# A change to a kernel

A Trainium2 kernel in raw Bass. Each change is traced through the code before it is run; then its result is given, and at the end why.

## The kernel

This version passes the check below.

~~~python
from contextlib import ExitStack
import concourse.bass as bass
from concourse import mybir
F32 = mybir.dt.float32
I32 = mybir.dt.int32
ALU = mybir.AluOpType
ACT = mybir.ActivationFunctionType
AX_X = mybir.AxisListType.X
P = 128
RING = 4
BIG = float(1 << 20)
LN_EPS = 1e-5
BN_EPS = 1e-5
class Turn:
    def __init__(self, eng, i, j, shift=0, known=None):
        self.eng, self.i, self.j, self.shift, self.known = eng, i, j, shift, {} if known is None else known
        if isinstance(i, int):
            self.i, self.shift = i + shift, 0
    def back(self, n):
        at = self.j - n
        return Turn(self.eng, self.i, at % RING, self.shift + at // RING, self.known)
    def within(self, turns):
        return not isinstance(self.i, int) or 0 <= RING * self.i + self.j < turns
    def exists(self):
        return not isinstance(self.i, int) or self.i >= 0
    def is_number(self, k):
        return isinstance(self.i, int) and RING * self.i + self.j == k
    def linear(self, scale, add):
        if isinstance(self.i, int):
            return scale * self.i + add
        if (scale, add) not in self.known:
            self.known[scale, add] = self.eng.snap(self.i * scale + add)
        return self.known[scale, add]
    def count(self, unit):
        return self.linear(unit, unit * (self.shift + 1))
    def count_all(self, unit, short=0):
        return self.linear(unit * RING, unit * (RING * self.shift + self.j + 1) - short)
    def at(self, step):
        return self.linear(step * RING, step * (RING * self.shift + self.j))
def wait_turn(eng, semaphore, turn, unit=1, short=0):
    if turn.exists():
        eng.wait_ge(semaphore, turn.count_all(unit, short))
def wait_slot(eng, semaphores, turn, count):
    if turn.exists():
        eng.wait_ge(semaphores[turn.j], turn.count(16 * count))
def run_turns(eng, body, looped, turns):
    for j in range(RING):
        body(Turn(eng, 0, j))
    with eng.Fori(1, looped // RING) as i:
        known = {}
        for j in range(RING):
            body(Turn(eng, i, j, known=known))
    for k in range(looped // RING * RING, turns):
        body(Turn(eng, k // RING, k % RING))
def gnn_layer(nc, x, src, dst, edge_attr, w_filter, b_filter, g_filter, be_filter,
              w_core, b_core, g_core, be_core, out):
    N, D = x.shape
    E = edge_attr.shape[0]
    G = 4
    C = 2 * D
    EDGE_COLS = -(-E // P)
    TURNS = EDGE_COLS // G
    DUP = P * EDGE_COLS - E
    NODE_ROWS = N // P
    REST = N - P * NODE_ROWS
    R = -(-NODE_ROWS // (TURNS - 3))
    NODE_TURNS = -(-NODE_ROWS // R)
    R_LAST = NODE_ROWS - R * (NODE_TURNS - 1)
    assert D == 64 and C == P and EDGE_COLS % G == 0 and TURNS % RING == 1 and DUP < EDGE_COLS
    assert 0 < REST <= P
    PA = (P - 1) // 16 * 16
    CHUNKS = TURNS + 1
    x_rows = x[0:P * NODE_ROWS, :].rearrange("(p r) d -> p r d", p=P)
    out_rows = out[0:P * NODE_ROWS, :].rearrange("(p r) d -> p r d", p=P)
    edge_rows = edge_attr[0:(P - 1) * EDGE_COLS, :].rearrange("(p t) d -> p t d", p=P - 1)
    edge_last = edge_attr[E - EDGE_COLS:E, :].rearrange("(p t) d -> p t d", p=1)
    ctx = ExitStack()
    with ctx:
        def sb(name, shape, dt=F32):
            return ctx.enter_context(nc.sbuf_tensor(name, shape, dt))
        def sem(name):
            return ctx.enter_context(nc.semaphore(name))
        def sems(name):
            return [sem(f"{name}{j}") for j in range(RING)]
        ident = sb("ident", [P, P])
        lower = sb("lower", [P, P])
        ones = sb("ones", [P, P])
        w_cat = sb("w_cat", [P, 2 * D])
        w_edge = sb("w_edge", [P, D])
        wt_nodes = sb("wt_nodes", [P, C])
        wt_edge = sb("wt_edge", [D, C])
        bias = sb("bias", [P, 1])
        gamma = sb("gamma", [P, 1])
        beta = sb("beta", [P, 1])
        ln_eps = sb("ln_eps", [P, 1])
        idx = sb("idx", [P, 2, EDGE_COLS + RING * G], I32)
        gather_idx = sb("gather_idx", [P, RING, 2, G], I32)
        dst_once = sb("dst_once", [P, EDGE_COLS], I32)
        dst_next = sb("dst_next", [P, EDGE_COLS], I32)
        same = sb("same", [P, EDGE_COLS])
        falls = sb("falls", [P, EDGE_COLS])
        dst_f = sb("dst_f", [P, EDGE_COLS])
        goes_now = sb("goes_now", [P, RING, G])
        run_idx = sb("run_idx", [P, EDGE_COLS], I32)
        goes_on = sb("goes_on", [P, EDGE_COLS])
        nfalls = sb("nfalls", [P, 1])
        is_sorted = sb("is_sorted", [P, 1])
        unsorted = sb("unsorted", [P, 1], I32)
        pre = sb("pre", [P, TURNS * G * P])
        nodes = sb("nodes", [P, RING, R, D])
        node_y = sb("node_y", [P, RING, R, D])
        node_sq = sb("node_sq", [P, R, D])
        node_sum = sb("node_sum", [P, R])
        node_var = sb("node_var", [P, 2, R])
        node_ln = sb("node_ln", [P, R])
        node_v = sb("node_v", [P, 2, R])
        node_root = sb("node_root", [P, 2, R])
        newton = sb("newton", [P, 2, R])
        node_rstd = sb("node_rstd", [P, R])
        ends = sb("ends", [P, RING, G, 2, D])
        edge = sb("edge", [P, RING, G, D])
        mean_of = sb("mean_of", [P, P])
        centre_of = sb("centre_of", [P, P])
        ends_t = sb("ends_t", [P, 2, G * P])
        edge_t = sb("edge_t", [D, RING, G * P])
        ends_sq = sb("ends_sq", [P, G * P])
        ends_ln = sb("ends_ln", [P, G * P])
        ends_rstd = sb("ends_rstd", [P, 2, G * P])
        ends_h = sb("ends_h", [P, 2, G * P])
        stats = sb("stats", [P, CHUNKS, 6])
        rest = sb("rest", [P, 6, D])
        rest_c = sb("rest_c", [P, 8])
        moments = sb("moments", [P, 2])
        bn = sb("bn", [P, 8])
        bn_root, root_gamma, neg_mean, bn_scale, bn_shift = (bn[:, k:k + 1] for k in (1, 4, 5, 6, 7))
        an = ends_t
        logs = ends_rstd[:].rearrange("p b (t c) -> p b t c", t=G)
        exps = ends_sq[:].rearrange("p (t c) -> p t c", t=G)
        spare = ends_h[:].rearrange("p b (t n d) -> p n b t d", t=G, n=2)
        gate = spare[:, 0]
        c_abs = spare[:, 1, 0]
        signal = sb("signal", [P, G, D])
        msg = sb("msg", [P, G, D])
        run = sb("run", [P, RING, G, D])
        scatter_idx = sb("scatter_idx", [P, RING, G], I32)
        key = sb("key", [P, 1])
        keys = sb("keys", [P, P])
        equal = sb("equal", [P, P])
        earlier = sb("earlier", [P, P])
        repeats = sb("repeats", [P, 2])
        once_idx = sb("once_idx", [P, 1], I32)
        part = sb("part", [P, D])
        total = sb("total", [P, D])
        def banks(name, shape):
            return [ctx.enter_context(nc.psum_tensor(f"{name}{b}", shape, F32)) for b in range(2)]
        turned_ps = banks("turned_ps", [P, G * P])
        centred_ps = banks("centred_ps", [P, G * P])
        pre_ps = banks("pre_ps", [P, G * P])
        edge_ps = ctx.enter_context(nc.psum_tensor("edge_ps", [P, G * P], F32))
        var_ps = ctx.enter_context(nc.psum_tensor("var_ps", [P, G * P], F32))
        w_ps, k_ps = centred_ps
        idx_loaded = sem("idx_loaded")
        const_loaded = sem("const_loaded")
        const_made = sem("const_made")
        act_waited = sem("act_waited")
        pe_waited = sem("pe_waited")
        waited = sem("waited")
        mean_cleared = sem("mean_cleared")
        pads_set = sem("pads_set")
        w_turned = sem("w_turned")
        w_ready = sem("w_ready")
        rest_loaded = sem("rest_loaded")
        rest_stored = sem("rest_stored")
        rest_var = sem("rest_var")
        rest_ready = sem("rest_ready")
        rest_ln = sem("rest_ln")
        rest_rstd = sem("rest_rstd")
        link = sem("link")
        bn_ready = sem("bn_ready")
        falls_ready = sem("falls_ready")
        falls_summed = sem("falls_summed")
        runs_ready = sem("runs_ready")
        idx_staged = sem("idx_staged")
        gathered = sems("gathered")
        nodes_loaded = sems("nodes_loaded")
        edges_loaded = sems("edges_loaded")
        node_summed = sem("node_summed")
        node_centred = sem("node_centred")
        node_squared = sem("node_squared")
        node_var_ready = sem("node_var_ready")
        node_ln_ready = sem("node_ln_ready")
        node_root_ready = sem("node_root_ready")
        newton_1 = sem("newton_1")
        newton_2 = sem("newton_2")
        node_rstd_ready = sem("node_rstd_ready")
        node_h_ready = sem("node_h_ready")
        y_ready = sem("y_ready")
        y_stored = sems("y_stored")
        centre_ready = sem("centre_ready")
        edge_turned = sem("edge_turned")
        turned = sem("turned")
        ends_copied = sem("ends_copied")
        edge_copied = sem("edge_copied")
        centred = sem("centred")
        squared = sem("squared")
        var_done = sem("var_done")
        ln_ready = sem("ln_ready")
        rstd_ready = sem("rstd_ready")
        h_ready = sem("h_ready")
        multiplied = sem("multiplied")
        pre_copied = sem("pre_copied")
        counted = sem("counted")
        bn_var = sem("bn_var")
        bn_ln = sem("bn_ln")
        bn_rstd = sem("bn_rstd")
        affine_done = sem("affine_done")
        act_turned = sem("act_turned")
        gate_exp = sem("gate_exp")
        abs_done = sem("abs_done")
        core_exp = sem("core_exp")
        log_done = sem("log_done")
        gate_ready = sem("gate_ready")
        signal_ready = sem("signal_ready")
        msg_ready = sem("msg_ready")
        run_step = sem("run_step")
        sidx_staged = sem("sidx_staged")
        goes_staged = sem("goes_staged")
        scattered = sems("scattered")
        run_kept = sem("run_kept")
        def combine_sems(name):
            return {s: sem(f"{name}_{s}") for s in
                    ("key", "keys", "turned", "equal", "earlier", "counted", "flagged", "idx", "part", "summed",
                     "total", "added")}
        tail = combine_sems("tail")
        each = combine_sems("each")
        block = ctx.enter_context(nc.Block())
        LOOPED = NODE_TURNS - 1
        LAST = TURNS - 1
        CONST_LOADED = 16 * (4 + 6 + 6)
        IDX_LOADED = 16 * 6
        CONST_MADE = 9
        @block.sync
        def _(sp):
            for k, table in enumerate((dst, src)):
                rows = table[0:(P - 1) * EDGE_COLS].rearrange("(p t) -> p t", p=P - 1)
                sp.dma_start(idx[0:PA, k, 0:EDGE_COLS], rows[0:PA, :]).then_inc(idx_loaded, 16)
                sp.dma_start(idx[PA:P - 1, k, 0:EDGE_COLS], rows[PA:P - 1, :]).then_inc(idx_loaded, 16)
                sp.dma_start(idx[P - 1:P, k, 0:EDGE_COLS],
                             table[E - EDGE_COLS:E].rearrange("(p t) -> p t", p=1)).then_inc(idx_loaded, 16)
            def loads(t):
                if t.within(NODE_TURNS):
                    rows = R_LAST if t.is_number(NODE_TURNS - 1) else R
                    wait_turn(sp, y_ready, t.back(RING))
                    sp.dma_start(nodes[:, t.j, 0:rows, :], x_rows[:, bass.ds(t.at(R), rows), :]).then_inc(
                        nodes_loaded[t.j], 16)
                if t.within(TURNS):
                    wait_turn(sp, edge_turned, t.back(RING))
                    for d, s in ((edge[0:PA], edge_rows[0:PA]), (edge[PA:P - 1], edge_rows[PA:P - 1]),
                                 (edge[P - 1:P], edge_last)):
                        sp.dma_start(d[:, t.j, :, :], s[:, bass.ds(t.at(G), G), :]).then_inc(edges_loaded[t.j], 16)
            def store(t):
                if not t.within(NODE_TURNS):
                    return
                rows = R_LAST if t.is_number(NODE_TURNS - 1) else R
                wait_turn(sp, y_ready, t)
                sp.dma_start(out_rows[:, bass.ds(t.at(R), rows), :], node_y[:, t.j, 0:rows, :]).then_inc(
                    y_stored[t.j], 16)
            def turn(t):
                store(t.back(RING))
                loads(t)
                if t.is_number(1):
                    small_loads()
            def small_loads():
                sp.dma_start(rest[0:REST, 0, :], x[P * NODE_ROWS:N, :]).then_inc(rest_loaded, 16)
                for w, at in ((w_filter, 0), (w_core, D)):
                    sp.dma_start(w_cat[at:at + D, :], w[:, 0:2 * D]).then_inc(const_loaded, 16)
                    sp.dma_start(w_edge[at:at + D, :], w[:, 2 * D:3 * D]).then_inc(const_loaded, 16)
                for col, filt, core in ((bias, b_filter, b_core), (gamma, g_filter, g_core),
                                        (beta, be_filter, be_core)):
                    for v, at in ((filt, 0), (core, D)):
                        sp.dma_start(col[at:at + D, :], v.rearrange("(d o) -> d o", o=1)).then_inc(const_loaded, 16)
                sp.wait_ge(pads_set, 3)
                rows = dst[0:(P - 1) * EDGE_COLS].rearrange("(p t) -> p t", p=P - 1)
                after = dst[1:(P - 1) * EDGE_COLS + 1].rearrange("(p t) -> p t", p=P - 1)
                for d, s in ((dst_once, rows), (dst_next, after)):
                    sp.dma_start(d[0:PA, :], s[0:PA, :]).then_inc(const_loaded, 16)
                    sp.dma_start(d[PA:P - 1, :], s[PA:P - 1, :]).then_inc(const_loaded, 16)
                sp.dma_start(dst_once[P - 1:P, DUP:EDGE_COLS],
                             dst[E - EDGE_COLS + DUP:E].rearrange("(p t) -> p t", p=1)).then_inc(const_loaded, 16)
                sp.dma_start(dst_next[P - 1:P, 0:EDGE_COLS - 1],
                             dst[E - EDGE_COLS + 1:E].rearrange("(p t) -> p t", p=1)).then_inc(const_loaded, 16)
            run_turns(sp, turn, LOOPED, TURNS + RING)
            sp.wait_ge(rest_ready, 1)
            sp.dma_start(out[P * NODE_ROWS:N, :], rest[0:REST, 5, :]).then_inc(rest_stored, 16)
        @block.gpsimd
        def _(pool):
            nc.gpsimd.memset(idx[:, :, EDGE_COLS:], 0).then_inc(pads_set, 1)
            nc.gpsimd.memset(dst_once[:], int(BIG)).then_inc(pads_set, 1)
            nc.gpsimd.memset(dst_next[:], int(BIG)).then_inc(pads_set, 1)
            nc.gpsimd.memset(ident[:], 0.0).then_inc(const_made, 1)
            nc.gpsimd.memset(ones[:], 1.0).then_inc(const_made, 1)
            nc.gpsimd.memset(ln_eps[:], LN_EPS).then_inc(const_made, 1)
            nc.gpsimd.memset(goes_on[:, 0:1], 0.0).then_inc(const_made, 1)
            nc.gpsimd.memset(run[:, RING - 1, G - 1, :], 0.0).then_inc(const_made, 1)
            nc.gpsimd.memset(mean_of[:], 0.0).then_inc(mean_cleared, 1)
            pool.wait_ge(mean_cleared, 1)
            for half in range(2):
                part_of = slice(half * D, (half + 1) * D)
                nc.gpsimd.memset(mean_of[part_of, part_of], 1.0 / D).then_inc(const_made, 1)
            pool.wait_ge(const_made, 7)
            nc.gpsimd.affine_select(out=ident[:], in_=ident[:], compare_op=ALU.not_equal, fill=1.0, base=0,
                                    pattern=[[-1, P]], channel_multiplier=1).then_inc(const_made, 1)
            nc.gpsimd.affine_select(out=lower[:], in_=ones[:], compare_op=ALU.is_gt, fill=0.0, base=0,
                                    pattern=[[-1, P]], channel_multiplier=1).then_inc(const_made, 1)
            def gathers(t):
                wait_turn(pool, turned, t.back(RING))
                wait_turn(pool, idx_staged, t)
                pool.sem_inc(waited, 1)
                for tile in range(G):
                    for side in range(2):
                        pool.indirect_dma_start(
                            out=ends[:, t.j, tile, side, :], out_offset=None, in_=x,
                            in_offset=bass.IndirectOffsetOnAxis(ap=gather_idx[:, t.j, side, tile:tile + 1], axis=0),
                        ).then_inc(gathered[t.j], 16)
            run_turns(pool, gathers, TURNS, TURNS)
            end = Turn(pool, TURNS // RING, 0)
            for n in range(RING):
                wait_slot(pool, y_stored, Turn(pool, 0, NODE_TURNS - 1).back(n), 1)
            pool.wait_ge(rest_stored, 16)
            last_row = pool.snap(pool.to_reg(N - 1))
            def add_rows(values, index):
                return pool.indirect_dma_start(
                    out=out, out_offset=bass.IndirectOffsetOnAxis(ap=index, axis=0), in_=values, in_offset=None,
                    bounds_check=last_row, oob_is_err=False, compute_op=ALU.add)
            def scatter(t):
                wait_turn(pool, sidx_staged, t)
                for tile in range(G):
                    if t.is_number(TURNS - 1) and tile == G - 1:
                        continue
                    wait_turn(pool, run_step, t, G, G - 1 - tile)
                    pool.sem_inc(waited, 1)
                    add_rows(run[:, t.j, tile, :], scatter_idx[:, t.j, tile:tile + 1]).then_inc(scattered[t.j], 16)
            run_turns(pool, scatter, TURNS, TURNS)
            for n in range(1, RING):
                wait_slot(pool, scattered, end.back(n), G)
            pool.wait_ge(scattered[end.j], end.count(16 * G) - 16)
            with pool.If(pool.value_load(unsorted[0:1, 0:1], min_val=0, max_val=E)):
                with pool.Fori(0, EDGE_COLS - 1) as t:
                    pool.wait_ge(each["total"], pool.snap(t + 1))
                    pool.wait_ge(each["idx"], pool.snap(t + 1))
                    pool.sem_inc(waited, 1)
                    add_rows(total[:], once_idx[:]).then_inc(each["added"], 16)
                    pool.wait_ge(each["added"], pool.snap(16 * t + 16))
            pool.wait_ge(tail["total"], 1)
            pool.wait_ge(tail["idx"], 1)
            add_rows(total[:], once_idx[:]).then_inc(tail["added"], 16)
            pool.wait_ge(tail["added"], 16)
        @block.scalar
        def _(act):
            def stage_idx(t):
                nc.scalar.copy(gather_idx[:, t.j, :, :], idx[:, :, bass.ds(t.at(G), G)]).then_inc(idx_staged, 1)
            nc.scalar.preload_act_table_set("natural_log_exp_and_others")
            act.wait_ge(idx_loaded, IDX_LOADED)
            act.wait_ge(pads_set, 3)
            for j in range(RING):
                stage_idx(Turn(act, 0, j))
            act.wait_ge(w_turned, 1)
            nc.scalar.copy(wt_nodes[:], w_ps[:, 0:C]).then_inc(w_ready, 1)
            nc.scalar.copy(wt_edge[:], w_ps[0:D, C:2 * C]).then_inc(w_ready, 1)
            act.wait_ge(rest_var, 1)
            act.wait_ge(const_made, CONST_MADE)
            nc.scalar.activation(rest_c[0:REST, 3:4], rest_c[0:REST, 2:3], ACT.Ln, bias=ln_eps[0:REST, :],
                                 scale=1.0 / D).then_inc(rest_ln, 1)
            act.wait_ge(rest_ln, 1)
            nc.scalar.activation(rest_c[0:REST, 4:5], rest_c[0:REST, 3:4], ACT.Exp, scale=-0.5).then_inc(rest_rstd, 1)
            def copy_turned(t):
                if not t.within(TURNS):
                    return
                wait_turn(act, multiplied, t.back(RING))
                wait_turn(act, edge_turned, t)
                nc.scalar.copy(edge_t[:, t.j, :], edge_ps[0:D, :]).then_inc(edge_copied, 1)
                wait_turn(act, centred, t.back(2))
                wait_turn(act, turned, t)
                nc.scalar.copy(ends_t[:, t.j % 2, :], turned_ps[t.j % 2][:]).then_inc(ends_copied, 1)
                if not t.is_number(TURNS - 1):
                    stage_idx(t.back(-RING))
            def root_ends(t):
                if not t.within(TURNS):
                    return
                wait_turn(act, h_ready, t.back(2))
                wait_turn(act, var_done, t)
                nc.scalar.activation(ends_ln[:], var_ps[:], ACT.Ln, bias=ln_eps[:], scale=1.0).then_inc(ln_ready, 1)
                wait_turn(act, ln_ready, t)
                nc.scalar.activation(ends_rstd[:, t.j % 2, :], ends_ln[:], ACT.Exp, scale=-0.5).then_inc(
                    rstd_ready, 1)
            def keep_pre(t):
                if not t.within(TURNS):
                    return
                wait_turn(act, multiplied, t)
                act.wait_ge(const_loaded, CONST_LOADED)
                nc.scalar.activation(pre[:, bass.ds(t.at(G * P), G * P)], pre_ps[t.j % 2][:], ACT.Identity,
                                     bias=bias[:], scale=1.0).then_inc(pre_copied, 1)
            def square_nodes(t):
                if not t.within(NODE_TURNS):
                    return
                wait_turn(act, node_var_ready, t.back(1))
                wait_turn(act, node_centred, t)
                nc.scalar.activation(node_sq[:], node_y[:, t.j], ACT.Square).then_inc(node_squared, 1)
            def square_ends(t):
                if not t.within(TURNS):
                    return
                wait_turn(act, var_done, t.back(1))
                wait_turn(act, centred, t)
                nc.scalar.activation(ends_sq[:], centred_ps[t.j % 2][:], ACT.Square).then_inc(squared, 1)
            def root_nodes(t):
                if not t.within(NODE_TURNS):
                    return
                b = t.j % 2
                wait_turn(act, node_h_ready, t.back(2))
                wait_turn(act, node_var_ready, t)
                nc.scalar.activation(node_ln[:], node_var[:, b, :], ACT.Ln, bias=ln_eps[:], scale=1.0 / D).then_inc(
                    node_ln_ready, 1)
                nc.scalar.activation(node_v[:, b, :], node_var[:, b, :], ACT.Identity, bias=ln_eps[:], scale=1.0 / D)
                wait_turn(act, node_ln_ready, t)
                nc.scalar.activation(node_root[:, b, :], node_ln[:], ACT.Exp, scale=-0.5).then_inc(
                    node_root_ready, 1)
            def turn(t):
                root_ends(t.back(1))
                keep_pre(t.back(2))
                square_nodes(t)
                copy_turned(t)
                square_ends(t)
                root_nodes(t)
            def last_turn(t):
                root_ends(t.back(1))
                keep_pre(t.back(2))
                keep_pre(t.back(1))
                copy_turned(t)
                square_ends(t)
                root_ends(t)
                keep_pre(t)
            run_turns(act, turn, LOOPED, TURNS - 1)
            last_turn(Turn(act, LAST // RING, LAST % RING))
            end = Turn(act, TURNS // RING, 0)
            act.wait_ge(bn_var, 1)
            nc.scalar.activation(bn[:, 0:1], moments[:, 1:2], ACT.Ln, bias=ln_eps[:], scale=1.0).then_inc(bn_ln, 1)
            act.wait_ge(bn_ln, 1)
            nc.scalar.activation(bn_root, bn[:, 0:1], ACT.Exp, scale=-0.5).then_inc(bn_rstd, 1)
            def keep_runs(t):
                if not t.exists():
                    return
                wait_turn(act, run_step, t, G)
                act.sem_inc(act_waited, 1)
                nc.scalar.copy(pre[:, bass.ds(t.at(G * P), G * D)],
                               run[:, t.j, :, :].rearrange("p t d -> p (t d)")).then_inc(run_kept, 1)
            def affine(t):
                wait_turn(act, act_turned, t.back(2))
                nc.scalar.activation(an[:, t.j % 2, :], pre[:, bass.ds(t.at(G * P), G * P)], ACT.Identity,
                                     bias=bn_shift, scale=bn_scale).then_inc(affine_done, 1)
            def exponentials(t):
                b = t.j % 2
                edges = turned_ps[b][:].rearrange("p (t c) -> p t c", t=G)
                wait_turn(act, act_turned, t)
                nc.scalar.activation(c_abs, edges[:, :, D:C], ACT.Abs).then_inc(abs_done, 1)
                wait_turn(act, log_done, t.back(1))
                nc.scalar.activation(exps[:, :, 0:D], edges[:, :, 0:D], ACT.Exp).then_inc(gate_exp, 1)
                wait_turn(act, abs_done, t)
                nc.scalar.activation(exps[:, :, D:C], c_abs, ACT.Exp, scale=-1.0).then_inc(core_exp, 1)
                if not t.is_number(LAST):
                    affine(t.back(-1))
                wait_turn(act, gate_exp, t)
                wait_turn(act, core_exp, t)
                wait_turn(act, signal_ready, t.back(2))
                nc.scalar.activation(logs[:, b], exps[:], ACT.Ln, bias=ones[:, 0:1], scale=1.0).then_inc(log_done, 1)
                wait_turn(act, log_done, t)
                wait_turn(act, msg_ready, t.back(2))
                nc.scalar.activation(gate[:, b], logs[:, b, :, 0:D], ACT.Exp, scale=-1.0).then_inc(gate_ready, 1)
                keep_runs(t.back(1))
            act.wait_ge(bn_ready, 1)
            affine(Turn(act, 0, 0))
            run_turns(act, exponentials, TURNS, TURNS)
            keep_runs(end)
        @block.tensor
        def _(pe):
            def combine(s, n):
                pe.wait_ge(s["keys"], n)
                nc.tensor.transpose(k_ps[:, 0:P], keys[:], ident[:]).then_inc(s["turned"], 1)
                pe.wait_ge(s["equal"], n)
                pe.wait_ge(s["part"], n)
                nc.tensor.matmul(w_ps[:, 0:D], equal[:], part[:], start=True, stop=True).then_inc(s["summed"], 1)
            pe.wait_ge(const_made, CONST_MADE)
            pe.wait_ge(const_loaded, CONST_LOADED)
            nc.tensor.transpose(w_ps[:, 0:C], w_cat[:], ident[:])
            nc.tensor.transpose(w_ps[0:D, C:2 * C], w_edge[:], ident[:]).then_inc(w_turned, 1)
            pe.wait_ge(falls_ready, 1)
            nc.tensor.matmul(k_ps[:, 0:1], ones[:], nfalls[:], start=True, stop=True).then_inc(falls_summed, 1)
            pe.wait_ge(w_ready, 2)
            pe.wait_ge(centre_ready, 1)
            def turn_rows(t):
                if not t.within(TURNS):
                    return
                b = t.j % 2
                wait_turn(pe, edge_copied, t.back(1))
                wait_slot(pe, edges_loaded, t, 3)
                pe.sem_inc(pe_waited, 1)
                for tile in range(G):
                    last = nc.tensor.transpose(edge_ps[0:D, tile * P:(tile + 1) * P], edge[:, t.j, tile, :],
                                               ident[:])
                last.then_inc(edge_turned, 1)
                wait_turn(pe, ends_copied, t.back(2))
                wait_slot(pe, gathered, t, 2 * G)
                for tile in range(G):
                    last = nc.tensor.transpose(turned_ps[b][:, tile * P:(tile + 1) * P],
                                               ends[:, t.j, tile].rearrange("p s d -> p (s d)"), ident[:])
                last.then_inc(turned, 1)
            def centre(t):
                if not t.within(TURNS):
                    return
                wait_turn(pe, h_ready, t.back(2))
                wait_turn(pe, ends_copied, t)
                nc.tensor.matmul(centred_ps[t.j % 2][:], centre_of[:], ends_t[:, t.j % 2, :], start=True,
                                 stop=True).then_inc(centred, 1)
            def variance(t):
                if not t.within(TURNS):
                    return
                wait_turn(pe, ln_ready, t.back(1))
                wait_turn(pe, squared, t)
                nc.tensor.matmul(var_ps[:], mean_of[:], ends_sq[:], start=True, stop=True).then_inc(var_done, 1)
            def product(t):
                if not t.within(TURNS):
                    return
                b = t.j % 2
                wait_turn(pe, pre_copied, t.back(2))
                wait_turn(pe, edge_copied, t)
                nc.tensor.matmul(pre_ps[b][:], wt_edge[:], edge_t[:, t.j, :], start=True, stop=False)
                wait_turn(pe, h_ready, t)
                nc.tensor.matmul(pre_ps[b][:], wt_nodes[:], ends_h[:, b, :], start=False, stop=True).then_inc(
                    multiplied, 1)
            def turn(t):
                variance(t.back(1))
                product(t.back(2))
                turn_rows(t)
                centre(t)
            def last_turn(t):
                variance(t.back(1))
                product(t.back(2))
                product(t.back(1))
                turn_rows(t)
                centre(t)
                variance(t)
                product(t)
            run_turns(pe, turn, LOOPED, TURNS - 1)
            last_turn(Turn(pe, LAST // RING, LAST % RING))
            def turn_activations(t):
                b = t.j % 2
                wait_turn(pe, signal_ready, t.back(2))
                wait_turn(pe, affine_done, t)
                pe.wait_ge(const_made, CONST_MADE)
                for tile in range(G):
                    at = slice(tile * P, (tile + 1) * P)
                    last = nc.tensor.transpose(turned_ps[b][:, at], an[:, b, at], ident[:])
                last.then_inc(act_turned, 1)
            run_turns(pe, turn_activations, TURNS, TURNS)
            pe.wait_ge(runs_ready, 1)
            with pe.If(pe.value_load(unsorted[0:1, 0:1], min_val=0, max_val=E)):
                with pe.Fori(0, EDGE_COLS - 1) as t:
                    combine(each, pe.snap(t + 1))
            combine(tail, 1)
        @block.vector
        def _(dve):
            links = [0]
            def linked(instruction):
                links[0] += 1
                instruction.then_inc(link, 1)
                dve.wait_ge(link, links[0])
            V = nc.vector
            def per_row(col):
                return col.unsqueeze(2).to_broadcast([P, R, D])
            dve.wait_ge(const_loaded, CONST_LOADED)
            dve.wait_ge(idx_loaded, IDX_LOADED)
            dve.wait_ge(const_made, CONST_MADE)
            V.tensor_tensor(centre_of[:], ident[:], mean_of[:], ALU.subtract).then_inc(centre_ready, 1)
            linked(V.tensor_tensor(falls[:], dst_next[:], idx[:, 0, 0:EDGE_COLS], ALU.is_lt))
            V.reduce_sum(nfalls[:], falls[:], axis=AX_X).then_inc(falls_ready, 1)
            linked(V.tensor_tensor(same[:], dst_next[:], dst_once[:], ALU.is_equal))
            linked(V.tensor_copy(dst_f[:], dst_once[:]))
            dve.wait_ge(falls_summed, 1)
            linked(V.tensor_scalar(is_sorted[:], k_ps[:, 0:1], 0.0, None, ALU.is_equal))
            linked(V.tensor_copy(unsorted[:], k_ps[:, 0:1]))
            linked(V.tensor_scalar(goes_on[:, 1:EDGE_COLS], same[:, 0:EDGE_COLS - 1], is_sorted[:], None, ALU.mult))
            linked(V.tensor_scalar(falls[:], same[:], -1.0, 1.0, ALU.mult, ALU.add))
            linked(V.tensor_scalar(same[:], falls[:], is_sorted[:], -BIG, ALU.mult, ALU.mult))
            V.scalar_tensor_tensor(run_idx[:], same[:], BIG, dst_f[:], ALU.add, ALU.add).then_inc(runs_ready, 1)
            r = slice(0, REST)
            dve.wait_ge(rest_loaded, 16)
            linked(V.reduce_sum(rest_c[r, 0:1], rest[r, 0, :], axis=AX_X))
            linked(V.tensor_scalar(rest_c[r, 1:2], rest_c[r, 0:1], 1.0 / D, None, ALU.mult))
            linked(V.tensor_scalar(rest[r, 1, :], rest[r, 0, :], rest_c[r, 1:2], None, ALU.subtract))
            linked(V.tensor_tensor(rest[r, 2, :], rest[r, 1, :], rest[r, 1, :], ALU.mult))
            V.reduce_sum(rest_c[r, 2:3], rest[r, 2, :], axis=AX_X).then_inc(rest_var, 1)
            dve.wait_ge(rest_rstd, 1)
            v, root = rest_c[r, 5:6], rest_c[r, 4:5]
            linked(V.tensor_scalar(v, rest_c[r, 2:3], 1.0 / D, LN_EPS, ALU.mult, ALU.add))
            linked(V.tensor_scalar(rest_c[r, 6:7], v, root, root, ALU.mult, ALU.mult))
            linked(V.tensor_scalar(rest_c[r, 6:7], rest_c[r, 6:7], -0.5, 1.5, ALU.mult, ALU.add))
            linked(V.tensor_scalar(rest_c[r, 7:8], rest_c[r, 6:7], root, None, ALU.mult))
            linked(V.tensor_scalar(rest[r, 3, :], rest[r, 1, :], 0.0, rest_c[r, 7:8], ALU.max, ALU.mult))
            V.tensor_tensor(rest[r, 5, :], rest[r, 3, :], rest[r, 0, :], ALU.add).then_inc(rest_ready, 1)
            linked(V.tensor_scalar(gamma[0:D, :], gamma[0:D, :], -1.0, None, ALU.mult))
            linked(V.tensor_scalar(beta[0:D, :], beta[0:D, :], -1.0, None, ALU.mult))
            def sum_nodes(t):
                if not t.within(NODE_TURNS):
                    return
                wait_slot(dve, nodes_loaded, t, 1)
                V.reduce_sum(node_sum[:], nodes[:, t.j], axis=AX_X).then_inc(node_summed, 1)
            def centre_nodes(t):
                if not t.within(NODE_TURNS):
                    return
                wait_slot(dve, y_stored, t.back(RING), 1)
                wait_turn(dve, node_summed, t)
                V.scalar_tensor_tensor(node_y[:, t.j], per_row(node_sum[:]), -1.0 / D, nodes[:, t.j], ALU.mult,
                                       ALU.add).then_inc(node_centred, 1)
            def variance_nodes(t):
                if not t.within(NODE_TURNS):
                    return
                wait_turn(dve, node_squared, t)
                V.reduce_sum(node_var[:, t.j % 2, :], node_sq[:], axis=AX_X).then_inc(node_var_ready, 1)
            def newton_nodes_1(t):
                if not t.within(NODE_TURNS):
                    return
                wait_turn(dve, node_root_ready, t)
                V.tensor_tensor(newton[:, 0, :], node_v[:, t.j % 2, :], node_root[:, t.j % 2, :], ALU.mult).then_inc(
                    newton_1, 1)
            def newton_nodes_2(t):
                if not t.within(NODE_TURNS):
                    return
                wait_turn(dve, newton_1, t)
                V.scalar_tensor_tensor(newton[:, 1, :], newton[:, 0, :], -0.5, node_root[:, t.j % 2, :], ALU.mult,
                                       ALU.mult).then_inc(newton_2, 1)
            def newton_nodes_3(t):
                if not t.within(NODE_TURNS):
                    return
                wait_turn(dve, newton_2, t)
                V.scalar_tensor_tensor(node_rstd[:], newton[:, 1, :], 1.5, node_root[:, t.j % 2, :], ALU.add,
                                       ALU.mult).then_inc(node_rstd_ready, 1)
            def h_nodes(t):
                if not t.within(NODE_TURNS):
                    return
                wait_turn(dve, node_rstd_ready, t)
                V.scalar_tensor_tensor(node_y[:, t.j], node_y[:, t.j], 0.0, per_row(node_rstd[:]), ALU.max,
                                       ALU.mult).then_inc(node_h_ready, 1)
            def add_nodes(t):
                if not t.within(NODE_TURNS):
                    return
                wait_turn(dve, node_h_ready, t)
                V.tensor_tensor(node_y[:, t.j], node_y[:, t.j], nodes[:, t.j], ALU.add).then_inc(y_ready, 1)
            def normalise_ends(t):
                if not t.within(TURNS):
                    return
                b = t.j % 2
                wait_turn(dve, multiplied, t.back(2))
                wait_turn(dve, rstd_ready, t)
                V.scalar_tensor_tensor(ends_h[:, b, :], centred_ps[b][:], 0.0, ends_rstd[:, b, :], ALU.max,
                                       ALU.mult).then_inc(h_ready, 1)
            def count_stats(t):
                if not t.within(TURNS):
                    return
                wait_turn(dve, pre_copied, t)
                dve.wait_ge(const_made, CONST_MADE)
                cols = pre[:, bass.ds(t.at(G * P), G * P)].rearrange("c (t p) -> c t p", t=G)
                V.bn_stats(stats[:, bass.ds(t.at(1), 1), :], cols[:, :, 0:P - 1]).then_inc(counted, 1)
            def turn(t):
                sum_nodes(t)
                normalise_ends(t.back(1))
                newton_nodes_1(t.back(1))
                centre_nodes(t)
                newton_nodes_2(t.back(1))
                count_stats(t.back(3))
                newton_nodes_3(t.back(1))
                h_nodes(t.back(1))
                variance_nodes(t)
                add_nodes(t.back(1))
            def last_turn(t):
                normalise_ends(t.back(1))
                for n in (3, 2, 1):
                    count_stats(t.back(n))
                normalise_ends(t)
                count_stats(t)
            run_turns(dve, turn, LOOPED, TURNS - 1)
            last_turn(Turn(dve, LAST // RING, LAST % RING))
            end = Turn(dve, TURNS // RING, 0)
            last_cols = pre[:].rearrange("c (t p) -> c t p", p=P)[:, DUP:EDGE_COLS, P - 1]
            linked(V.bn_stats(stats[:, TURNS, :], last_cols))
            wait_turn(dve, counted, end)
            V.bn_aggr(moments[:], stats[:]).then_inc(bn_var, 1)
            dve.wait_ge(bn_var, 1)
            linked(V.tensor_scalar(neg_mean, moments[:, 0:1], -1.0, None, ALU.mult))
            dve.wait_ge(bn_rstd, 1)
            V.tensor_tensor(root_gamma, bn_root, gamma[:], ALU.mult)
            linked(V.tensor_scalar(bn[:, 2:3], moments[:, 1:2], BN_EPS, bn_root, ALU.add, ALU.mult))
            linked(V.tensor_scalar(bn[:, 3:4], bn[:, 2:3], bn_root, -0.5, ALU.mult, ALU.mult))
            linked(V.tensor_scalar(bn_scale, bn[:, 3:4], 1.5, root_gamma, ALU.add, ALU.mult))
            V.scalar_tensor_tensor(bn_shift, bn_scale, neg_mean, beta[:], ALU.mult, ALU.add).then_inc(bn_ready, 1)
            def messages(t):
                b = t.j % 2
                core = turned_ps[b][:].rearrange("p (t c) -> p t c", t=G)[:, :, D:C]
                wait_turn(dve, log_done, t)
                V.scalar_tensor_tensor(signal[:], core, 0.0, logs[:, b, :, D:C], ALU.max, ALU.add).then_inc(signal_ready, 1)
                wait_slot(dve, scattered, t.back(RING), G)
                dve.wait_ge(const_made, CONST_MADE)
                V.tensor_copy(scatter_idx[:, t.j, :], run_idx[:, bass.ds(t.at(G), G)]).then_inc(sidx_staged, 1)
                V.tensor_copy(goes_now[:, t.j, :], goes_on[:, bass.ds(t.at(G), G)]).then_inc(goes_staged, 1)
                wait_turn(dve, gate_ready, t)
                wait_turn(dve, signal_ready, t)
                V.tensor_tensor(msg[:], signal[:], gate[:, b], ALU.mult).then_inc(msg_ready, 1)
                wait_turn(dve, run_kept, t.back(RING))
                wait_turn(dve, goes_staged, t)
                wait_turn(dve, msg_ready, t)
                for tile in range(G):
                    if tile:
                        before = run[:, t.j, tile - 1, :]
                        wait_turn(dve, run_step, t, G, G - tile)
                    else:
                        before = run[:, (t.j - 1) % RING, G - 1, :]
                        wait_turn(dve, run_step, t.back(1), G)
                    V.scalar_tensor_tensor(run[:, t.j, tile, :], before, goes_now[:, t.j, tile:tile + 1],
                                           msg[:, tile, :], ALU.mult, ALU.add).then_inc(run_step, 1)
            run_turns(dve, messages, TURNS, TURNS)
            def combine(s, n, values, index):
                V.tensor_copy(key[:], index).then_inc(s["key"], 1)
                V.tensor_copy(part[:], values).then_inc(s["part"], 1)
                dve.wait_ge(s["key"], n)
                V.tensor_copy(keys[:], key[:].to_broadcast([P, P])).then_inc(s["keys"], 1)
                dve.wait_ge(s["turned"], n)
                V.tensor_scalar(equal[:], k_ps[:, 0:P], key[:], None, ALU.is_equal).then_inc(s["equal"], 1)
                dve.wait_ge(s["equal"], n)
                V.tensor_tensor(earlier[:], equal[:], lower[:], ALU.mult).then_inc(s["earlier"], 1)
                dve.wait_ge(s["earlier"], n)
                V.reduce_sum(repeats[:, 0:1], earlier[:], axis=AX_X).then_inc(s["counted"], 1)
                dve.wait_ge(s["counted"], n)
                V.tensor_scalar(repeats[:, 1:2], repeats[:, 0:1], 0.0, BIG, ALU.is_gt, ALU.mult).then_inc(
                    s["flagged"], 1)
                dve.wait_ge(s["flagged"], n)
                V.tensor_tensor(once_idx[:], repeats[:, 1:2], key[:], ALU.add).then_inc(s["idx"], 1)
                dve.wait_ge(s["summed"], n)
                V.tensor_copy(total[:], w_ps[:, 0:D]).then_inc(s["total"], 1)
            wait_turn(dve, run_kept, end)
            with dve.If(dve.value_load(unsorted[0:1, 0:1], min_val=0, max_val=E)):
                with dve.Fori(0, EDGE_COLS - 1) as t:
                    n = dve.snap(t + 1)
                    kept = (t // G) * (G * P) + (t % G) * D
                    combine(each, n, pre[:, bass.ds(kept, D)], dst_f[:, bass.ds(t, 1)])
                    dve.wait_ge(each["added"], dve.snap(16 * t + 16))
            combine(tail, 1, run[:, (TURNS - 1) % RING, G - 1, :], dst_f[:, EDGE_COLS - 1:EDGE_COLS])
_INS = ["x", "src", "dst", "edge_attr_64", "L0_gnn_W_filter", "L0_gnn_b_filter", "L0_gnn_gamma_filter",
        "L0_gnn_beta_filter", "L0_gnn_W_core", "L0_gnn_b_core", "L0_gnn_gamma_core", "L0_gnn_beta_core"]
def kernel(**inputs):
    import numpy as np
    import concourse.bacc as bacc
    from concourse.bass_utils import run_bass_kernel_spmd
    nc = bacc.Bacc("TRN2", target_bir_lowering=False, num_devices=1)
    arrays, args = {}, []
    for name in _INS:
        a = np.ascontiguousarray(inputs[name])
        arrays[f"in_{name}"] = a
        args.append(nc.dram_tensor(f"in_{name}", a.shape, mybir.dt.from_np(a.dtype), kind="ExternalInput").ap())
    out = nc.dram_tensor("out", arrays["in_x"].shape, F32, kind="ExternalOutput").ap()
    gnn_layer(nc, *args, out)
    r = run_bass_kernel_spmd(nc, [arrays], core_ids=[0])
    return r.results[0]["out"]
~~~

## The check

Each version is built for the chip and then run in the instruction-level simulator with its race detector on. The run must end, and the outputs must be finite and agree with the reference within bounds. A version can fail by a data race, a semaphore race, a deadlock, NaN or inf, wrong values, a read of memory that it has not written, or a refusal by the build. The simulator fills memory that was never written with NaN and refuses most reads of bytes that still belong to an earlier tile.

## Change 1, to the kernel above

~~~diff
--- before.py
+++ after.py
@@ -425,12 +425,17 @@
                 nc.scalar.activation(node_root[:, b, :], node_ln[:], ACT.Exp, scale=-0.5).then_inc(
                     node_root_ready, 1)
             def turn(t):
+                square_nodes(t)
+                copy_turned(t)
+                keep_pre(t.back(2))
+                root_ends(t.back(1))
+                square_ends(t)
+                root_nodes(t)
+            def late_turn(t):
                 root_ends(t.back(1))
                 keep_pre(t.back(2))
-                square_nodes(t)
                 copy_turned(t)
                 square_ends(t)
-                root_nodes(t)
             def last_turn(t):
                 root_ends(t.back(1))
                 keep_pre(t.back(2))
@@ -439,7 +444,9 @@
                 square_ends(t)
                 root_ends(t)
                 keep_pre(t)
-            run_turns(act, turn, LOOPED, TURNS - 1)
+            run_turns(act, turn, LOOPED, NODE_TURNS)
+            for k in range(NODE_TURNS, TURNS - 1):
+                late_turn(Turn(act, k // RING, k % RING))
             last_turn(Turn(act, LAST // RING, LAST % RING))
             end = Turn(act, TURNS // RING, 0)
             act.wait_ge(bn_var, 1)
@@ -537,6 +544,11 @@
                 nc.tensor.matmul(pre_ps[b][:], wt_nodes[:], ends_h[:, b, :], start=False, stop=True).then_inc(
                     multiplied, 1)
             def turn(t):
+                turn_rows(t)
+                variance(t.back(1))
+                product(t.back(2))
+                centre(t)
+            def late_turn(t):
                 variance(t.back(1))
                 product(t.back(2))
                 turn_rows(t)
@@ -549,7 +561,9 @@
                 centre(t)
                 variance(t)
                 product(t)
-            run_turns(pe, turn, LOOPED, TURNS - 1)
+            run_turns(pe, turn, LOOPED, NODE_TURNS)
+            for k in range(NODE_TURNS, TURNS - 1):
+                late_turn(Turn(pe, k // RING, k % RING))
             last_turn(Turn(pe, LAST // RING, LAST % RING))
             def turn_activations(t):
                 b = t.j % 2
~~~

### Trace

**Step 1: the hunks.**
- Hunk 1 (ACT `turn`): the order becomes `square_nodes(t)`, `copy_turned(t)`, `keep_pre(t-2)`, `root_ends(t-1)`, `square_ends(t)`, `root_nodes(t)`. It was `root_ends(t-1)`, `keep_pre(t-2)`, `square_nodes(t)`, `copy_turned(t)`, and so on. It touches `node_sq`, `edge_t`, `ends_t`, `gather_idx`, `pre`, `ends_ln`, `ends_rstd` and `ends_sq`, and the semaphores `node_squared`, `edge_copied`, `ends_copied`, `idx_staged`, `pre_copied`, `ln_ready`, `rstd_ready` and `squared`. `late_turn` has the old order without the node work.
- Hunk 2 (ACT): `run_turns(act, turn, LOOPED, NODE_TURNS)`, then a Python loop of `late_turn` up to TURNS-2.
- Hunk 3 (PE `turn`): `turn_rows(t)` moves in front of `variance(t-1)` and `product(t-2)`. It touches `edge_ps`, `turned_ps`, `var_ps` and `pre_ps`. `late_turn` keeps the old order.
- Hunk 4 (PE): the same split of the turn loop.

**Step 2: turn coverage in hunks 2 and 4.** LOOPED = NODE_TURNS - 1. `run_turns` emits turns 0..3, then the hardware loop for i = 1..LOOPED//4 - 1, then k from LOOPED//4*4 to NODE_TURNS - 1. The `late_turn` loop takes NODE_TURNS..TURNS-2, and `last_turn` takes TURNS-1. With R = ceil(NODE_ROWS/(TURNS-3)), NODE_TURNS is at most TURNS-3, so every turn appears once. The node functions dropped from `late_turn` are no-ops there, because `within(NODE_TURNS)` is false for k >= NODE_TURNS. The counts are intact.

**Step 3: PE order, hunk 3.** Does `turn_rows(t)` in front of `variance(t-1)` wait on something that comes later? It waits for `edge_copied` of t-1, `edges_loaded` of t, `ends_copied` of t-2 and `gathered` of t. The first and third come from ACT's `copy_turned` in turns t-1 and t-2. The gathers of t wait on `turned` of t-4 and `idx_staged` of t; the latter is issued by ACT in turn t-4, or up front for the first four. None of these needs PE's `variance(t-1)` or `product(t-2)` of the same turn. For t=1, `edge_copied` >= 1 comes from ACT turn 0. This order can proceed. The overwritten `edge_ps` and `turned_ps[b]` are still covered by the two copied-semaphore waits.

**Step 4: ACT `copy_turned(t)` in front of `root_ends(t-1)`.** It waits for `multiplied` of t-4, `edge_turned` of t, `centred` of t-2 and `turned` of t. PE's new order supplies `edge_turned` and `turned` at the head of turn t, so this pair of moves fits together. With PE's old order, `variance(t-1)` would have stood first, and its inputs `squared` of t-1 and `ln_ready` of t-2 both come from ACT turn t-1. `keep_pre(t-2)` waits for `multiplied` of t-2, from PE `product(t-2)` in turn t. That needs `h_ready` of t-2, which DVE issues in its turn t-1 from `rstd_ready` of t-2, from ACT turn t-1. No cycle appears among these.

**Step 5: ACT `square_nodes(t)` at the head of the turn.** Its lines are `wait_turn(act, node_var_ready, t.back(1))` and `wait_turn(act, node_centred, t)`. Who increments `node_centred`, and what must run before it?
DVE's `turn(t)` is unchanged: `sum_nodes(t)`, `normalise_ends(t.back(1))`, `newton_nodes_1(t.back(1))`, `centre_nodes(t)`, and so on. `centre_nodes` holds `.then_inc(node_centred, 1)`. So on DVE `normalise_ends(t-1)` precedes it, and that has `wait_turn(dve, rstd_ready, t)` on its own argument t-1.
`rstd_ready` is incremented only in ACT's `root_ends`, and `root_ends(t-1)` is called in ACT turn t, now fourth, after `square_nodes(t)`.

Trip t=0:
- ACT `square_nodes(0)`: `back(1)` is i=-1, so `exists()` is false and there is no wait on `node_var_ready`. It waits for `node_centred` >= 1.
- DVE turn 0: `normalise_ends(-1)` returns because `within` gives -1. `newton_nodes_1` likewise. `centre_nodes(0)` runs and brings `node_centred` to 1.
- ACT proceeds: `copy_turned(0)`, `keep_pre` and `root_ends` return, `square_ends(0)`, then `root_nodes(0)` after `node_var_ready` = 1. `rstd_ready` is still 0.

Trip t=1:
- ACT `square_nodes(1)`: `node_var_ready` >= 1 is met by DVE turn 0. Then `node_centred` >= `count_all(1)` = 0*4 + (0 + 1 + 1) = 2.
- DVE turn 1: `sum_nodes(1)` issues once its load has arrived. `normalise_ends(0)`: `multiplied` of -2 does not exist; `rstd_ready` >= 1 blocks, since the value is 0.
- The only increment to 1 is `root_ends(0)`, in ACT turn 1, behind the blocked `square_nodes(1)`.
- `centre_nodes(1)`, which would bring `node_centred` to 2, stands behind the blocked `normalise_ends(0)`.

ACT waits for DVE and DVE waits for ACT. In the old order `root_ends(0)` stood first in ACT turn 1 and broke this.

**Step 6: can the cycle be escaped?** Both waits are `wait_ge` on each engine's own in-order instruction stream, and the Trainium skill's PSUM page describes the ScalarE and VectorE queues as strict FIFO, so neither can pull the later work forward. It needs `1 < NODE_TURNS`. The exact N is not printed, but TURNS % 4 == 1 and the pipelined node layout with `LOOPED = NODE_TURNS - 1` driving the hardware loop imply many node turns. With a single node turn the code would make little sense: `R_LAST`, four `y_stored` slots and a `Fori(1, LOOPED // RING)` all presume several.

**Step 7: does anything fail before turn 1?** In turn 0 ACT writes `node_sq` after `node_centred` = 1, as before. PE turn 0 runs `turn_rows(0)` and `centre(0)` only; `centre` waits for `ends_copied` >= 1 before it reads `ends_t`. PE turn 1 can run `turn_rows(1)` only up to its edge half: the ends half follows once gathered, and then `variance(0)` needs `squared` >= 1, which is available. `centre(1)` then waits for `ends_copied` >= 2, which never comes. `edge_ps` is rewritten after `edge_copied` >= 1. No unordered access is found, and no operand changes, so the build has nothing new to refuse.

**Step 8: weighing.** The PE reorder and the early `copy_turned` are sound. The move of `square_nodes(t)` ahead of `root_ends(t-1)` closes a loop with DVE's `normalise_ends(t-1)` before `centre_nodes(t)`, on every schedule, at turn 1. The forecast is a hang: ACT at `node_centred` >= 2, DVE at `rstd_ready` >= 1, with the other engines stalling behind them.

Verdict before the run: it deadlocks (chance of passing: 2 in 100).

### Result

The version deadlocked.

~~~text
DeadlockException: Deadlock detected!
simulate(): machine quiescent with 27 timeline(s) still parked — deadlock:
  core 0 I-1437: parked on SemWait { wait: SyncWait { sync_type: semaphore, id: 152, ant_name: Some("ends_copied"), wait_mode: sem_ge_imm, wait_value: Some(2), wait_reg: None }, receive_overhead_ns: 29 }
  core 0 I-1917: parked on SemWait { wait: SyncWait { sync_type: semaphore, id: 158, ant_name: Some("rstd_ready"), wait_mode: sem_ge_imm, wait_value: Some(1), wait_reg: None }, receive_overhead_ns: 7 }
[cut]
~~~

## Trying a fix

Step 5 found it: `rstd_ready` >= 1 is DVE's `normalise_ends(0)`, and `ends_copied` >= 2 is PE's `centre(1)`, stalled as step 7 foresaw. ACT's `node_centred` wait likely lies in the cut. `square_nodes(t)` must follow `root_ends(t-1)`; the other moves can stay.

~~~diff
--- before.py
+++ after.py
@@ -426,8 +426,8 @@
                     node_root_ready, 1)
             def turn(t):
-                square_nodes(t)
                 copy_turned(t)
                 keep_pre(t.back(2))
                 root_ends(t.back(1))
+                square_nodes(t)
                 square_ends(t)
                 root_nodes(t)
~~~

`root_ends(t-1)` now raises `rstd_ready` before ACT waits for `node_centred`. The waits ahead of it look only to PE's turn t and earlier ACT and DVE turns: `variance(t-1)` and `product(t-2)` take `squared`, `ln_ready` and `h_ready` from there. No count or buffer guard changes. The remaining risk is a race that the hang hid, in the new early `copy_turned` or at the handover to `late_turn`; the waits appear to cover both. Chance of passing: 92 in 100.

The patched version passed the check.

The pass confirms that the cycle is gone with only `square_nodes(t)` moved; this version was not run on a chip. The patch cures the fault, giving up `square_nodes(t)` at the turn's head.

"must follow" is too strong: by the code, DVE's `centre_nodes(t)` ahead of `normalise_ends(t.back(1))` would also break it. "look only to" is false: `keep_pre` also waits for SP's `const_loaded`. The cause guessed at left-out lines for ACT's wait.

## Why change 1 failed

The deciding rule comes from the code: each engine meets its waits in program order, and ACT and DVE each needed work behind the other's wait. In the passing kernel `root_ends(t.back(1))` came first in ACT's turn and protected these lines.

A chip would hang too: the Trainium skill's page on debugging hangs names an unsatisfiable set of semaphore waits as a cause.

The trace in hindsight. Step 5 decided it, and its cycle is the real one. The result confirms the DVE wait that it names and step 7's stall on PE.

Step 7 is badly worded in "can run `turn_rows(1)` only up to its edge half": taken alone that is false, and its own next clause lets the ends half follow. At t=1 `ends_copied` of t-2 does not exist, and `gathered` for slot 1 needs 128, which its 8 gathers supply, so both halves run.

Step 6 rested on a guess that NODE_TURNS exceeds 1, since N is not printed. The observed stop supports it, because with one node turn `square_nodes(1)` would return at once. Steps 3 and 4, which call the PE reorder and the early `copy_turned` sound, agree with the patched version, which keeps both and passed.

To carry over. When calls are reordered inside one engine's software-pipelined turn, list for each wait moved forward the increment that meets it and every wait in front of that increment on its own engine. Then check that none of those needs, directly or through another engine's waits, a call now placed behind the moved wait, starting with the first turn in which all of them are active.
